# A change to a kernel

A Trainium2 kernel in raw Bass for eight cores. Each change is traced through the code before it is run; then its result is given, and at the end why.

## The inputs

From the reference program:

~~~python
kernel_name = 'mk_seq_postln_d1_jaxref_1024_f1c22a'
~~~

The reference program's inputs, by name, type and shape, before any split over the cores:

~~~text
L0_attn_src: float32 [2, 8192, 1024]
L0_attn_ln1_g: float32 [1024]
L0_attn_ln1_b: float32 [1024]
L0_attn_ln2_g: float32 [1024]
L0_attn_ln2_b: float32 [1024]
L0_attn_W1: float32 [1024, 4096]
L0_attn_b1: float32 [4096]
L0_attn_W2: float32 [4096, 1024]
L0_attn_b2: float32 [1024]
L0_ffn_Wg: float32 [8, 1024]
L0_ffn_bg: float32 [8]
L0_ffn_w1: float32 [8, 2048, 1024]
L0_ffn_w2: float32 [8, 1024, 1024]
~~~

## The kernel

This version passes the check below. Parts that the changes do not touch are left out, as marked.

~~~python
import numpy as np
import ml_dtypes
import concourse.bass as bass
import concourse.mybir as mybir
from concourse.bass_utils import run_bass_kernel_spmd
F32 = mybir.dt.float32
BF16 = mybir.dt.bfloat16
I32 = mybir.dt.int32
U32 = mybir.dt.uint32
AF = mybir.ActivationFunctionType
ALU = mybir.AluOpType
AX = mybir.AxisListType
NCORES = 8
T = 2048
HALO = 256
TH = T + 2 * HALO
D = 1024
DC = 8
H = 16
S = 8192
DFF = 4096
NHC = DFF // 128
NT = T // 128
NKT = TH // 128
NB = NT // 2
NU = NT * 8
E = 8
MDFF = 2048
LN_EPS = 1e-5
CAP = 640
CT = CAP // 128
CH = CAP // 2
NSLOT = E * CAP
ROW = 1088
BIG = 4096.0
W_CT = 512
W_F = 520
W_S = 528
W_T = 536
PRE = (0, 1, 2, 4, 6)
SBUF_BASE = 16512
SBUF_END = 229376 - 64
class Bump:
    def __init__(self, lo, hi):
        self.at, self.hi = lo, hi
    def take(self, nbytes):
        o = (self.at + 31) // 32 * 32
        self.at = o + nbytes
        assert self.at <= self.hi, (self.at, self.hi)
        return o
class Builder:
    def __init__(self):
        nc = self.nc = bass.Bass("TRN2", target_bir_lowering=False)
        assert nc.sbuf_base <= SBUF_BASE, nc.sbuf_base
        self.te, self.ve, self.se, self.sy, self.ge = nc.tensor, nc.vector, nc.scalar, nc.sync, nc.gpsimd
        self.n_own = 0
        self.r_slot = nc.gpsimd.to_reg(NSLOT - 1)
        self.r_tok = nc.gpsimd.to_reg(T - 1)
        self.dram()
        self.sbuf()
        self.sems()
        self.sp_attention()
        self.pool_attention()
# ... lines 64 to 72 left out
    def dram(self):
        nc = self.nc
        def ext(name, shape, dt=F32):
            return nc.dram_tensor(name, shape, dt, kind="ExternalInput").ap()
# ... lines 77 to 79 left out
        self.d_w2 = ext("w2", [DFF, D])
        self.d_b1T = ext("b1T", [128, NHC])
        self.d_rows = ext("rows", [5, D])
        self.d_bg = ext("bg", [1, E])
# ... lines 84 to 91 left out
        self.d_out = nc.dram_tensor("out", [T, D], F32, kind="ExternalOutput").ap()
        self.d_y = nc.dram_tensor("y_d", [T, D], F32, kind="Internal").ap()
        self.d_acc = nc.dram_tensor("acc_d", [T, D], F32, kind="Internal").ap()
        self.d_pw1 = nc.dram_tensor("pw1_d", [len(PRE), 128, DC, MDFF], BF16, kind="Internal").ap()
        self.d_pw2 = nc.dram_tensor("pw2_d", [len(PRE), 128, DC, D], BF16, kind="Internal").ap()
        self.d_xg = nc.dram_tensor("xg_d", [NSLOT, ROW // 2], I32, kind="Internal").ap()
    def sbuf(self):
        nc = self.nc
        def at(name, shape, dt, off):
            return nc.alloc_sbuf_tensor_at(name, shape, dt, offset=off).ap()
        cb = Bump(SBUF_BASE, SBUF_BASE + 4352)
        def con(name, shape, dt):
            n = int(np.prod(shape[1:])) * (2 if dt == BF16 else 4)
            return at(name, shape, dt, cb.take(n))
# ... lines 106 to 111 left out
        self.BG = con("bg_s", [128, E], F32)
        self.B1T = con("b1t_s", [128, NHC], F32)
        self.MISC = con("misc_s", [128, 48], F32)
        self.VONES = con("vones_s", [128, NKT], BF16)
# ... lines 116 to 125 left out
        self.ST = [con(f"st{k}_s", [128, 12], F32) for k in range(4)]
        self.MV = [con(f"mv{k}_s", [128, 2], F32) for k in range(4)]
        self.VE = [con(f"vee{k}_s", [128, 1], F32) for k in range(4)]
        self.RS = [con(f"rs{k}_s", [128, 1], F32) for k in range(4)]
        self.RD = [con(f"rd{k}_s", [128, 6], F32) for k in range(2)]
        g = self.G = {}
# ... lines 132 to 150 left out
        RO = W2O + 65536
        self.W1 = at("w1_s", [128, DC, DFF], BF16, W1O)
        self.W2 = at("w2_s", [128, NHC, D], BF16, W2O)
        nb = Bump(RO, SBUF_END)
        u01 = nb.take(2 * 4096)
# ... lines 156 to 160 left out
        RA = nb.at
# ... lines 162 to 165 left out
        x = Bump(W2O + 49152, W2O + 65536)
        self.ES = at("es", [128, 4, 1280], BF16, x.take(4 * 2560))
        self.TMP = at("tmpa", [128, 2, 384], F32, x.take(2 * 1536))
        self.ONESF = at("onesf_s", [1, 128], F32, x.take(512))
        self.IDENTF = at("identf_s", [128, 128], F32, x.take(512))
        b = Bump(RA, SBUF_END)
        u23 = b.take(2 * 4096)
        self.U = [at("u0", [128, D], F32, u01), at("u1", [128, D], F32, u01 + 4096),
                  at("u2", [128, D], F32, u23), at("u3", [128, D], F32, u23 + 4096)]
        self.HQ = at("hq", [128, NHC, 256], BF16, b.take(16384))
        self.UT = at("ut", [128, DC, 256], BF16, b.take(4096))
        self.G2 = at("g2_s", [128, D], F32, b.take(4096))
        self.B2F = at("b2f_s", [3, D], F32, u23 + 4096)
        self.B2R = at("b2r_s", [3, D], BF16, b.take(2048))
        self.B2L = at("b2l_s", [128, D], F32, b.take(4096))
        self.SB = [at(f"sb{k}", [128, D], F32, b.take(4096)) for k in range(2)]
        self.HII = [at(f"hi{k}", [128, ROW // 2], I32, b.take(ROW * 2)) for k in range(2)]
        self.HI = [x.bitcast(BF16) for x in self.HII]
        self.LO = at("lo", [128, D], BF16, b.take(2048))
        self.HT = at("ht", [128, DC, 128], BF16, b.take(2048))
        self.W1E = [at(f"w1e{k}", [128, DC, MDFF], BF16, W1O + 32768 * k) for k in range(2)]
        self.W2E = [at(f"w2e{k}", [128, DC, D], BF16, W2O + 16384 * k) for k in range(2)]
        w = Bump(W2O + 32768, W2O + 65536)
        self.XT = [at(f"xt{k}", [128, DC, CAP], BF16, w.take(DC * CAP * 2)) for k in range(2)]
        self.AB = at("ab", [128, DC, CAP], BF16, w.take(DC * CAP * 2))
        c = Bump(RO, SBUF_END)
        self.XGI = [at(f"xgs{k}", [128, CT, ROW // 2], I32, c.take(CT * ROW * 2)) for k in range(2)]
        self.GA = [at(f"ga{k}", [128, D], F32, c.take(4096)) for k in range(8)]
        self.OS = [at(f"os{k}", [128, D], F32, c.take(4096)) for k in range(3)]
        self.SG = [at(f"sg{k}", [128, CAP], BF16, c.take(CAP * 2)) for k in range(2)]
        self.XGS = [x.bitcast(BF16) for x in self.XGI]
        self.XGF = [x.bitcast(F32) for x in self.XGI]
        f = Bump(RO, SBUF_END)
        self.FX = at("fx", [128, 4, D], BF16, f.take(8192))
        self.FY = at("fy", [128, 4, D], F32, f.take(16384))
        self.FXT = at("fxt", [128, DC, 512], BF16, f.take(8192))
        self.FA = at("fa", [128, DC, 512], BF16, f.take(8192))
        self.FSG = at("fsg", [128, 512], BF16, f.take(1024))
        self.FO = at("fo", [128, D], F32, f.take(4096))
        self.PS = nc.alloc_psum_tensor("ps", [128, 8, 512], F32).ap()
        self.PSB = self.PS.bitcast(BF16)
    def sems(self):
        sem = self.nc.alloc_semaphore
        self.c_key = [sem(f"c_key{k}") for k in range(7)]
        self.c_row = [sem(f"c_row{k}") for k in range(6)]
        self.c_ident, self.c_const, self.c_ffc, self.c_b2, self.c_g2 = (
            sem("c_" + x) for x in ("ident", "const", "ffc", "b2", "g2"))
        self.c_w1, self.c_w2, self.c_init = sem("c_w1"), sem("c_w2"), sem("c_init")
        self.c_y = [sem(f"c_y{k}") for k in range(3)]
        self.c_u = [sem(f"c_u{k}") for k in range(4)]
        self.c_acc = [sem(f"c_acc{k}") for k in range(4)]
        self.c_res = [sem(f"c_res{k}") for k in range(2)]
        self.c_sc = [sem(f"c_sc{k}") for k in range(2)]
        self.c_pw = [sem(f"c_pw{k}") for k in range(len(PRE))]
        self.c_e1 = [sem(f"c_e1{k}") for k in range(2)]
        self.c_e2 = [sem(f"c_e2{k}") for k in range(2)]
        self.c_d1 = [sem(f"c_d1{k}") for k in range(2)]
        self.c_d2 = [sem(f"c_d2{k}") for k in range(2)]
        self.c_xg = [sem(f"c_xg{k}") for k in range(2)]
        self.c_ga = [sem(f"c_ga{k}") for k in range(8)]
        self.c_gs = [sem(f"c_gs{k}") for k in range(8)]
        self.c_os = [sem(f"c_os{k}") for k in range(3)]
        self.v_own = sem("v_own")
        self.t_max, self.v_max = sem("t_max"), sem("v_max")
        self.t_s4, self.t_s, self.s_p, self.v_mask, self.t_pv = (
            sem(x) for x in ("t_s4", "t_s", "s_p", "v_mask", "t_pv"))
        self.v_div, self.v_y, self.p_val = sem("v_div"), sem("v_y"), sem("p_val")
        self.v_var = [sem(f"v_var{k}") for k in range(3)]
        self.p_rs = [sem(f"p_rs{k}") for k in range(3)]
        self.v_u, self.s_ub, self.t_ut, self.s_ut = (sem(x) for x in ("v_u", "s_ub", "t_ut", "s_ut"))
        self.v_hii, self.v_b2, self.p_res = sem("v_hii"), sem("v_b2"), sem("p_res")
        self.t_h, self.s_h, self.t_ff, self.t_q = (sem(x) for x in ("t_h", "s_h", "t_ff", "t_q"))
        self.v_ff, self.v_res, self.v_x = sem("v_ff"), sem("v_res"), sem("v_x")
        self.s_hi, self.v_lo, self.t_hi, self.s_hiT, self.t_gh, self.t_lo, self.s_loT, self.t_g = (
            sem(x) for x in ("s_hi", "v_lo", "t_hi", "s_hiT", "t_gh", "t_lo", "s_loT", "t_g"))
        self.v_df, self.s_ex, self.v_ind, self.t_cnt, self.v_cum, self.v_slot = (
            sem(x) for x in ("v_df", "s_ex", "v_ind", "t_cnt", "v_cum", "v_slot"))
        self.v_flag, self.p_zero = sem("v_flag"), sem("p_zero")
        self.t_xt, self.s_xt, self.v_xt = sem("t_xt"), sem("s_xt"), sem("v_xt")
        self.t_gate, self.t_up, self.s_silu, self.v_ab, self.t_o = (
            sem(x) for x in ("t_gate", "t_up", "s_silu", "v_ab", "t_o"))
        self.v_acc, self.v_mvar, self.p_mrs, self.v_out = (sem(x) for x in ("v_acc", "v_mvar", "p_mrs", "v_out"))
    def own(self, ins):
        self.n_own += 1
        ins.then_inc(self.v_own, 1)
        self.ve.wait_ge(self.v_own, self.n_own)
    def preload_set(self, name):
        from concourse.hw_specs import get_activation_tables
        names = list(get_activation_tables(self.nc.m.arch).keys())
        self.se.add_instruction(mybir.InstLoadActFuncSet(
            name=self.nc.get_next_instruction_name(), act_func_set_id=names.index(name),
            ins=[], outs=[]))
    def stats(self, k, src, var_ready):
        ve = self.ve
        ve.bn_stats(self.ST[k][:, 0:6], src[:, 0:512])
        self.own(ve.bn_stats(self.ST[k][:, 6:12], src[:, 512:1024]))
        self.own(ve.bn_aggr(self.MV[k], self.ST[k]))
        ve.tensor_scalar_add(self.VE[k], self.MV[k][:, 1:2], LN_EPS).then_inc(var_ready, 1)
    def rstd(self, k, ready):
        self.ge.tensor_tensor(self.RS[k], self.VE[k], self.MH, ALU.pow).then_inc(ready, 1)
    def sp_attention(self):
        sy = self.sy
        sy.dma_start(out=self.IDENT, in_=self.d_ident).then_inc(self.c_ident, 16)
        sy.dma_start(out=self.VONES, in_=self.d_vones).then_inc(self.c_const, 16)
        sy.dma_start(out=self.TRI, in_=self.d_tri).then_inc(self.c_const, 16)
# ... lines 271 to 291 left out
    def load_row(self, kt):
        self.sy.dma_start(out=self.SF[:, kt % 6],
                          in_=self.d_srcP[128 * kt:128 * kt + 128, :]).then_inc(self.c_row[kt % 6], 16)
    def load_u(self, t):
        sy = self.sy
        sy.wait_ge(self.c_y[t % 3], 16 * (t // 3 + 1))
        sy.dma_start(out=self.U[t % 4], in_=self.d_y[128 * t:128 * t + 128, :]).then_inc(self.c_u[t % 4], 16)
    def pool_attention(self):
        ge = self.ge
# ... lines 301 to 309 left out
        for i in range(NT):
            if i + 5 < NKT:
                if i >= 2:
                    ge.wait_ge(self.t_pv, 8 * (i - 1))
                self.build_v(i + 5)
            if i >= 1 and i + 6 < NKT:
                ge.wait_ge(self.t_s, 8 * i)
                self.load_key(i + 6)
# ... lines 318 to 325 left out
    def load_key(self, kt):
        self.ge.dma_start(out=self.SRCB[:, kt % 7], in_=self.d_srcTB[kt]).then_inc(self.c_key[kt % 7], 16)
    def build_v(self, kt):
        ge, sl = self.ge, kt % 7
        ge.wait_ge(self.c_row[kt % 6], 16 * (kt // 6 + 1))
        ge.tensor_copy(self.VTOK[:, sl, :, 64:65], self.VONES[:, kt:kt + 1].unsqueeze(1).broadcast_to([128, H, 1]))
        ge.tensor_copy(self.VTOK[:, sl, :, 0:64],
                       self.SF[:, kt % 6].rearrange("p (h d) -> p h d", h=H)).then_inc(self.p_val, 1)
    def load_w(self, i):
        if i < 8:
            r = self.d_w1.rearrange("(c p) n -> p c n", p=128)
            self.ge.dma_start(out=self.W1[:, i, :], in_=r[:, i, :]).then_inc(self.c_w1, 16)
        else:
            j = 4 * (i - 8)
            r = self.d_w2.rearrange("(c p) n -> p c n", p=128)
            self.ge.dma_start(out=self.W2[:, j:j + 4, :], in_=r[:, j:j + 4, :]).then_inc(self.c_w2, 16)
    def act_attention(self):
        se = self.se
        self.preload_set("exp_and_others")
        se.wait_ge(self.v_max, 4)
        for n in range(NU):
            b0 = 3 * (n % 2)
            se.wait_ge(self.t_s, n + 1)
            if n >= 4:
                se.wait_ge(self.t_pv, n - 3)
            src = bass.AP(self.PS.tensor, self.PS.offset + 512 * b0, [[4096, 128], [896, 2], [1, 640]])
            se.activation(self.ES[:, n % 4, :].rearrange("p (h k) -> p h k", h=2), src, AF.Exp,
                          bias=self.NEGM).then_inc(self.s_p, 1)
    def pe_attention(self):
        te, PS = self.te, self.PS
# ... lines 356 to 371 left out
        te, PS = self.te, self.PS
# ... lines 373 to 390 left out
    def pe_values(self, n):
        te, PS = self.te, self.PS
        i, hp = divmod(n, 8)
        g = 3 * i + hp // 3
        if hp == 0:
            te.wait_ge(self.p_val, i + 5)
        if hp % 3 == 0 and g >= 2:
            te.wait_ge(self.v_div, g - 1)
        te.wait_ge(self.v_mask, n + 1)
# ... lines 400 to 406 left out
    def dve_attention(self):
        ve, PS = self.ve, self.PS
# ... lines 409 to 422 left out
        for n in range(NU + 4):
            if 1 <= n < NU + 1:
                self.dve_mask(n - 1)
            if n >= 4 and n % 8 in (6, 1, 3):
                self.dve_divide(n - 4)
            if n == NU - 12:
# ... lines 429 to 436 left out
    def dve_mask(self, n):
        tri = self.TRI.unsqueeze(1).broadcast_to([128, 2, 2, 128])
        e = bass.AP(self.ES.tensor, self.ES.offset + (n % 4) * 1280, [[5120, 128], [640, 2], [512, 2], [1, 128]])
        self.ve.wait_ge(self.s_p, n + 1)
        self.ve.tensor_mul(e, e, tri).then_inc(self.v_mask, 1)
    def dve_divide(self, n):
        ve = self.ve
# ... lines 444 to 457 left out
    def affine(self, t):
        ve, k, u = self.ve, t % 2, self.U[t % 4]
        self.own(ve.scalar_tensor_tensor(u, u, self.MV[k][:, 0:1], self.G1, ALU.subtract, ALU.mult))
        ve.wait_ge(self.p_rs[0], t + 1)
        ve.scalar_tensor_tensor(u, u, self.RS[k], self.B1, ALU.mult, ALU.add).then_inc(self.v_u, 1)
    def sp_ffn(self):
        sy = self.sy
        self.attention_done(sy)
        self.rows_stored(sy)
        sy.dma_start(out=self.B2F, in_=self.d_rows[4:5, :].broadcast_to([3, D])).then_inc(self.c_b2, 16)
# ... lines 468 to 485 left out
    def attention_done(self, eng):
        eng.wait_ge(self.t_pv, NU)
        eng.wait_ge(self.s_p, NU)
        eng.wait_ge(self.v_y, 3 * NT)
        eng.wait_ge(self.v_u, 2)
    def rows_stored(self, eng):
        for t in range(NT - 3, NT):
            eng.wait_ge(self.c_y[t % 3], 16 * (t // 3 + 1))
    def load_res(self, t):
        self.sy.dma_start(out=self.SB[t % 2], in_=self.d_srcP[HALO + 128 * t:HALO + 128 * t + 128, :]
                          ).then_inc(self.c_res[t % 2], 16)
    def sp_post(self, t):
        sy = self.sy
        sy.wait_ge(self.v_x, t + 1)
        sy.dma_start(out=self.d_acc[128 * t:128 * t + 128, :], in_=self.U[t % 4]).then_inc(self.c_acc[t % 4], 16)
        if t + 2 < NT:
            sy.wait_ge(self.v_res, t + 1)
            self.load_res(t + 2)
    def pool_ffn(self):
        ge = self.ge
# ... lines 506 to 532 left out
    def pool_res(self, t):
        ge = self.ge
        ge.wait_ge(self.c_res[t % 2], 16 * (t // 2 + 1))
        ge.tensor_add(self.SB[t % 2], self.SB[t % 2], self.B2L).then_inc(self.p_res, 1)
    def pool_prep(self, t):
        self.ge.wait_ge(self.v_var[0], t + 1)
        self.rstd(t % 2, self.p_rs[0])
    def pool_post(self, t):
        ge = self.ge
        ge.wait_ge(self.v_var[1], t + 1)
        self.rstd(2 + t % 2, self.p_rs[1])
        ge.wait_ge(self.v_var[2], t + 1)
        self.rstd(2 + t % 2, self.p_rs[2])
        if t + 2 < NT:
            self.pool_res(t + 2)
    def precast(self, n):
        x, part = divmod(n, 3)
        if part < 2:
            lo = 4 * part
            out = self.d_pw1[x][:, lo:lo + 4, :]
            in_ = self.d_mw1[PRE[x]].rearrange("(c p) n -> p c n", p=128)[:, lo:lo + 4, :]
        else:
            out, in_ = self.d_pw2[x], self.d_mw2[PRE[x]].rearrange("(c p) n -> p c n", p=128)
        self.ge.dma_start(out=out, in_=in_).then_inc(self.c_pw[x], 16)
    def scatter(self, t):
        ge = self.ge
        ge.wait_ge(self.v_slot, t + 1)
        ge.wait_ge(self.s_hi, t + 1)
        ge.wait_ge(self.c_init, 16)
        for a in range(2):
            ge.indirect_dma_start(
                out=self.d_xg, out_offset=bass.IndirectOffsetOnAxis(ap=self.SI[t % 2][:, a:a + 1], axis=0),
                in_=self.HII[t % 2], in_offset=None, bounds_check=self.r_slot, oob_is_err=False
            ).then_inc(self.c_sc[t % 2], 16)
    def act_ffn(self):
        se = self.se
        self.attention_done(se)
        for t in (0, 1):
            self.act_cast(t)
            self.act_ut(t)
        se.wait_ge(self.v_hii, 3)
        se.wait_ge(self.c_ffc, 112)
        se.dma_start(out=self.d_xg.rearrange("(t p) c -> p t c", p=128),
                     in_=self.HII[1].unsqueeze(1).broadcast_to([128, NSLOT // 128, ROW // 2])
                     ).then_inc(self.c_init, 16)
        for b in range(NB):
            pa, pb, ta = 2 * b - 2, 2 * b - 1, 2 * b
            for hc in range(NHC):
                n = b * NHC + hc
                se.wait_ge(self.t_h, n + 1)
                se.activation(self.HQ[:, hc, :], self.PS[:, n % 2, 0:256], AF.Relu,
                              bias=self.B1T[:, hc:hc + 1]).then_inc(self.s_h, 1)
                if b == 0:
                    continue
                if hc == 1:
                    self.act_hiT(pa)
                if hc == 4:
                    self.act_loT(pa)
                if hc == 7:
                    self.act_gate(pa)
                if hc == 12:
                    self.act_hi(pb)
                if hc == 14:
                    self.act_hiT(pb)
                if hc == 17:
                    self.act_loT(pb)
                if hc == 20:
                    self.act_gate(pb)
            if b + 1 < NB:
                self.act_cast(ta + 2)
                se.wait_ge(self.t_h, NHC * (b + 1))
                self.act_ut(ta + 2)
                self.act_cast(ta + 3)
                self.act_ut(ta + 3)
            self.act_hi(ta)
        self.act_hiT(NT - 2)
        self.act_loT(NT - 2)
        self.act_gate(NT - 2)
        self.act_hi(NT - 1)
# ... lines 612 to 614 left out
    def act_cast(self, t):
        se = self.se
        se.wait_ge(self.v_u, t + 1)
        if t > 0:
            se.wait_ge(self.t_ut, t)
        se.copy(self.UBF, self.U[t % 4]).then_inc(self.s_ub, 1)
    def act_ut(self, t):
        se, c = self.se, 128 * (t % 2)
        se.wait_ge(self.t_ut, t + 1)
        se.copy(self.UT[:, :, c:c + 128],
                self.PSB[:, 3, :].rearrange("p (c n) -> p c n", c=DC)).then_inc(self.s_ut, 1)
    def act_hi(self, t):
        se = self.se
        se.wait_ge(self.v_x, t + 1)
        if t >= 2:
            se.wait_ge(self.c_sc[t % 2], 32 * ((t - 2) // 2 + 1))
        if t % 2:
            se.wait_ge(self.c_init, 16)
        se.copy(self.HI[t % 2][:, 0:D], self.U[t % 4]).then_inc(self.s_hi, 1)
    def act_hiT(self, t):
        se = self.se
        se.wait_ge(self.t_hi, t + 1)
        if t > 0:
            se.wait_ge(self.t_g, t)
        se.copy(self.HT, self.PSB[:, 3, :].rearrange("p (c n) -> p c n", c=DC)).then_inc(self.s_hiT, 1)
    def act_loT(self, t):
        se = self.se
        se.wait_ge(self.t_lo, t + 1)
        se.wait_ge(self.t_gh, t + 1)
        se.copy(self.HT, self.PSB[:, 3, :].rearrange("p (c n) -> p c n", c=DC)).then_inc(self.s_loT, 1)
    def act_gate(self, t):
        self.se.wait_ge(self.v_df, t + 1)
        self.se.activation(self.G["ex"], self.G["df"], AF.Exp).then_inc(self.s_ex, 1)
    def pe_ffn(self):
        te, PS = self.te, self.PS
        self.attention_done(te)
        for t in (0, 1):
            te.wait_ge(self.s_ub, t + 1)
            if t == 1:
                te.wait_ge(self.s_ut, 1)
            self.pe_turn(self.UBF, self.t_ut)
        te.wait_ge(self.c_w1, 128)
        for b in range(NB):
            pa, pb, ta, tb = 2 * b - 2, 2 * b - 1, 2 * b, 2 * b + 1
            te.wait_ge(self.s_ut, tb + 1)
            for hc in range(NHC):
                n = b * NHC + hc
                if n >= 2:
                    te.wait_ge(self.s_h, n - 1)
                for dc in range(DC):
                    mm = te.matmul(PS[:, n % 2, 0:256], self.W1[:, dc, 128 * hc:128 * hc + 128], self.UT[:, dc, :],
                                   start=(dc == 0), stop=(dc == DC - 1))
                mm.then_inc(self.t_h, 1)
                if b == 0:
                    continue
                if hc == 1:
                    self.pe_hi(pa)
                if hc == 4:
                    self.pe_lo(pa)
                if hc == 7:
                    self.pe_gate(pa)
                if hc == 12:
                    self.pe_count(pa)
                if hc == 14:
                    self.pe_hi(pb)
                if hc == 17:
                    self.pe_lo(pb)
                if hc == 20:
                    self.pe_gate(pb)
                if hc == 24:
                    self.pe_count(pb)
            te.wait_ge(self.c_w2, 128)
            te.wait_ge(self.v_b2, 1)
            for k, t in enumerate((ta, tb)):
                if t >= 2:
                    te.wait_ge(self.v_ff, t - 1)
                for hf in range(2):
                    te.matmul(PS[:, 4 + 2 * k + hf, :], self.ONESB[0:3, :], self.B2R[:, 512 * hf:512 * hf + 512],
                              start=True, stop=False)
                for hc in range(NHC):
                    te.wait_ge(self.s_h, b * NHC + hc + 1)
                    for hf in range(2):
                        mm = te.matmul(PS[:, 4 + 2 * k + hf, :], self.HQ[:, hc, 128 * k:128 * k + 128],
                                       self.W2[:, hc, 512 * hf:512 * hf + 512], start=False, stop=(hc == NHC - 1))
                    if t == NT - 1 and hc in (7, 15):
                        mm.then_inc(self.t_q, 1)
                    if k == 0 and b + 1 < NB and hc in (8, 22):
                        x = ta + 2 if hc == 8 else ta + 3
                        te.wait_ge(self.s_ub, x + 1)
                        if hc == 8 and b > 0:
                            te.wait_ge(self.s_loT, pb + 1)
                        else:
                            te.wait_ge(self.s_ut, x)
                        self.pe_turn(self.UBF, self.t_ut)
                    if t == NT - 1 and hc == 25:
                        self.pe_hi(ta)
                    if t == NT - 1 and hc == 28:
                        self.pe_lo(ta)
                mm.then_inc(self.t_ff, 1)
        self.pe_gate(NT - 2)
        self.pe_count(NT - 2)
        self.pe_hi(NT - 1)
        self.pe_lo(NT - 1)
        self.pe_gate(NT - 1)
        self.pe_count(NT - 1)
    def pe_turn(self, src, done):
        for dc in range(DC):
            mm = self.te.matmul(self.PSB[:, 3, 128 * dc:128 * dc + 128], src[:, 128 * dc:128 * dc + 128], self.IDENT,
                                is_transpose=True, start=True, stop=True)
        mm.then_inc(done, 1)
    def pe_hi(self, t):
        te = self.te
        te.wait_ge(self.s_hi, t + 1)
        if t > 0:
            te.wait_ge(self.s_loT, t)
        if t + 2 < NT:
            te.wait_ge(self.s_ut, min(t // 2 * 2 + 4, NT))
        self.pe_turn(self.HI[t % 2], self.t_hi)
    def pe_lo(self, t):
        te = self.te
        te.wait_ge(self.s_hiT, t + 1)
        if t > 0:
            te.wait_ge(self.v_cum, t)
        for dc in range(DC):
            mm = te.matmul(self.PS[:, 2, 0:16], self.HT[:, dc, :], self.WGC[:, dc, :], start=(dc == 0), stop=False)
        mm.then_inc(self.t_gh, 1)
        te.wait_ge(self.v_lo, t + 1)
        self.pe_turn(self.LO, self.t_lo)
    def pe_gate(self, t):
        te = self.te
        te.wait_ge(self.s_loT, t + 1)
        for dc in range(DC):
            mm = te.matmul(self.PS[:, 2, 0:8], self.HT[:, dc, :], self.WGC[:, dc, 0:8], start=False,
                           stop=(dc == DC - 1))
        mm.then_inc(self.t_g, 1)
    def pe_count(self, t):
        te = self.te
        te.wait_ge(self.v_ind, t + 1)
        te.matmul(self.PS[:, 2, 16:24], self.SUT, self.G["ind"], start=True, stop=True)
        te.matmul(self.PS[:, 2, 24:32], self.ONESB, self.G["ind"], start=False, stop=True,
                  skip_group_check=True).then_inc(self.t_cnt, 1)
    def dve_ffn(self):
        ve = self.ve
# ... lines 758 to 768 left out
        for k in range(3):
            self.own(ve.tensor_copy(lo, self.B2F))
            m = self.MISC[0:3, 16 + k:17 + k]
            if k == 0:
                ve.tensor_scalar(self.B2R, lo, m, None, ALU.mult)
            else:
                ve.scalar_tensor_tensor(self.B2R, lo, m, self.B2R, ALU.mult, ALU.add)
# ... lines 776 to 780 left out
        for b in range(NB):
            pa, pb, ta = 2 * b - 2, 2 * b - 1, 2 * b
            if b > 0:
                self.dve_post(pb)
                self.dve_gate(pa)
                self.dve_count(pa)
                self.dve_lo(pb)
                self.dve_gate(pb)
            if b + 1 < NB:
                self.dve_prep(ta + 2)
            if b > 0:
                self.dve_count(pb)
            if b + 1 < NB:
                self.dve_prep(ta + 3)
# ... lines 795 to 802 left out
    def dve_prep(self, t):
        self.ve.wait_ge(self.c_u[t % 4], 16 * (t // 4 + 1))
        self.stats(t % 2, self.U[t % 4], self.v_var[0])
        self.affine(t)
    def dve_post(self, t):
        ve = self.ve
# ... lines 809 to 811 left out
        ve.wait_ge(self.s_ub, t + 1)
        ve.tensor_add(u, u, self.PS[:, b:b + 2, :].rearrange("p b n -> p (b n)")).then_inc(self.v_ff, 1)
        ve.wait_ge(self.v_ff, t + 1)
        self.stats(k, u, self.v_var[1])
        self.own(ve.scalar_tensor_tensor(u, u, self.MV[k][:, 0:1], self.G2, ALU.subtract, ALU.mult))
        ve.wait_ge(self.p_rs[1], t + 1)
        ve.wait_ge(self.p_res, t + 1)
        ve.scalar_tensor_tensor(u, u, self.RS[k], self.SB[t % 2], ALU.mult, ALU.add).then_inc(self.v_res, 1)
        ve.wait_ge(self.v_res, t + 1)
        self.stats(k, u, self.v_var[2])
        ve.wait_ge(self.p_rs[2], t + 1)
        ve.tensor_scalar(u, u, self.MV[k][:, 0:1], self.RS[k], ALU.subtract, ALU.mult).then_inc(self.v_x, 1)
    def dve_lo(self, t):
        ve = self.ve
        ve.wait_ge(self.s_hi, t + 1)
        if t > 0:
            ve.wait_ge(self.t_lo, t)
        ve.tensor_sub(self.LO, self.U[t % 4], self.HI[t % 2][:, 0:D]).then_inc(self.v_lo, 1)
    def dve_gate(self, t):
        ve, g, PS = self.ve, self.G, self.PS
# ... lines 832 to 841 left out
        ve.tensor_tensor(g["mm"][:, 0:1], g["ixf"][:, 0:1], g["ixf"][:, 1:2], ALU.min)
        self.own(ve.tensor_tensor(g["mm"][:, 1:2], g["ixf"][:, 0:1], g["ixf"][:, 1:2], ALU.max))
# ... lines 844 to 852 left out
        ve.tensor_scalar(hii[:, W_F:W_F + 16].rearrange("p (a e) -> p a e", a=2), g["ohm"],
                         self.MISC[:, 32 + t:33 + t], BIG, ALU.mult, ALU.add)
        ve.tensor_scalar(hii[:, W_T:W_T + 1], self.MISC[:, 32 + t:33 + t], BIG, None, ALU.add)
        ve.wait_ge(self.s_ex, t + 1)
        self.own(ve.tensor_scalar_add(g["df"], g["ex"], 1.0))
# ... lines 858 to 862 left out
    def dve_count(self, t):
        ve, g, PS = self.ve, self.G, self.PS
        ve.wait_ge(self.t_cnt, t + 1)
        self.own(ve.tensor_add(g["sl"], PS[:, 2, 16:24], self.BASEC))
        ve.tensor_add(self.BASEC, PS[:, 2, 24:32], self.BASEC).then_inc(self.v_cum, 1)
        self.own(ve.tensor_mul(g["so"], g["oh"], g["sl"].unsqueeze(1).broadcast_to([128, 2, E])))
        self.own(ve.tensor_reduce(g["sf"], g["so"], AX.X, ALU.add))
        ve.tensor_copy(self.SI[t % 2], g["sf"]).then_inc(self.v_slot, 1)
    def moe(self):
        nc, ve, g = self.nc, self.ve, self.G
        self.preload_set("silu_and_others")
        sy = self.sy
        sy.wait_ge(self.t_h, NB * NHC)
        for e in (0, 1):
            self.sp_w1e(e)
# ... lines 878 to 883 left out
        self.own(ve.tensor_reduce(g["df"], g["sl"], AX.X, ALU.max))
        ve.tensor_scalar(self.FLAG, g["df"], float(CAP), None, ALU.is_gt).then_inc(self.v_flag, 1)
        for eng in (self.te, ve, self.se, sy, self.ge):
            eng.wait_ge(self.v_flag, 1)
# ... lines 888 to 904 left out
    def ffn_done(self, eng):
        eng.wait_ge(self.t_ff, NT)
        eng.wait_ge(self.v_cum, NT)
        eng.wait_ge(self.s_loT, NT)
        for k in range(2):
            eng.wait_ge(self.c_sc[k], 16 * NT)
        for k in range(4):
            eng.wait_ge(self.c_acc[k], 4 * NT)
    def sp_w1e(self, e):
        x = PRE.index(e)
        self.sy.wait_ge(self.c_pw[x], 48)
        self.sy.dma_start(out=self.W1E[e % 2], in_=self.d_pw1[x]).then_inc(self.c_e1[e % 2], 16)
    def sp_w2e(self, e):
        self.sy.dma_start(out=self.W2E[e % 2], in_=self.d_pw2[PRE.index(e)]).then_inc(self.c_e2[e % 2], 16)
    def sp_experts(self):
        sy = self.sy
        self.ffn_done(sy)
        self.load_xg(0)
        self.load_xg(1)
        for e in range(2, E):
            if e in PRE:
                sy.wait_ge(self.t_up, DC * (e - 1))
                self.sp_w1e(e)
                sy.wait_ge(self.t_o, CT * (e - 1))
                self.sp_w2e(e)
            sy.wait_ge(self.t_xt, CT * (e - 1))
            sy.wait_ge(self.v_acc, CT * (e - 1))
            for gi in range(CT * (e - 2), CT * (e - 1)):
                sy.wait_ge(self.c_gs[gi % 8], 16 * (gi // 8 + 1))
                sy.wait_ge(self.c_os[gi % 3], 16 * (gi // 3 + 1))
            self.load_xg(e)
    def load_xg(self, e):
        self.sy.dma_start(
            out=self.XGI[e % 2], in_=self.d_xg[CAP * e:CAP * e + CAP, :].rearrange("(t p) c -> p t c", p=128)
        ).then_inc(self.c_xg[e % 2], 16)
    def pool_experts(self):
        ge = self.ge
        self.ffn_done(ge)
        for k in range(8):
            ge.memset(self.GA[k], 0.0).then_inc(self.p_zero, 1)
        ge.wait_ge(self.p_zero, 8)
        for e in range(E):
            k = e % 2
            ge.wait_ge(self.c_xg[k], 16 * (e // 2 + 1))
            for t in range(CT):
                gi = CT * e + t
                if e >= 1:
                    p = CT * (e - 1) + t
                    if t == 0:
                        for x in range(p, p + CT):
                            ge.wait_ge(self.c_gs[x % 8], 16 * (x // 8 + 1))
                if gi >= 8:
                    ge.wait_ge(self.v_out, gi - 7)
                ge.indirect_dma_start(
                    out=self.GA[gi % 8], out_offset=None, in_=self.d_acc,
                    in_offset=bass.IndirectOffsetOnAxis(ap=self.XGI[k][:, t, W_T:W_T + 1], axis=0),
                    bounds_check=self.r_tok, oob_is_err=False).then_inc(self.c_ga[gi % 8], 16)
            if 1 <= e < E - 1 and e + 1 not in PRE:
                ge.wait_ge(self.t_o, CT * e)
                ge.dma_start(out=self.W2E[1 - k], in_=self.d_mw2[e + 1].rearrange("(c p) n -> p c n", p=128)
                             ).then_inc(self.c_d2[1 - k], 16)
            load = e + 2 < E and e + 2 not in PRE
            for t in range(CT):
                gi = CT * e + t
                ge.wait_ge(self.v_mvar, gi + 1)
                self.rstd(gi % 4, self.p_mrs)
                ge.wait_ge(self.v_acc, gi + 1)
                ge.indirect_dma_start(
                    out=self.d_acc,
                    out_offset=bass.IndirectOffsetOnAxis(ap=self.XGI[k][:, t, W_F + e:W_F + e + 1], axis=0),
                    in_=self.GA[gi % 8], in_offset=None, bounds_check=self.r_tok, oob_is_err=False
                ).then_inc(self.c_gs[gi % 8], 16)
                if load and t < 4:
                    if t == 0:
                        ge.wait_ge(self.t_up, DC * (e + 1))
                    ge.dma_start(
                        out=self.W1E[k][:, 2 * t:2 * t + 2, :],
                        in_=self.d_mw1[e + 2].rearrange("(c p) n -> p c n", p=128)[:, 2 * t:2 * t + 2, :]
                    ).then_inc(self.c_d1[k], 16)
                if t > 0:
                    self.pool_out(gi - 1)
            self.pool_out(CT * e + CT - 1)
        for k in range(3):
            ge.wait_ge(self.c_os[k], 16 * len(range(k, E * CT, 3)))
        for k in range(8):
            ge.wait_ge(self.c_gs[k], 16 * len(range(k, E * CT, 8)))
    def pool_out(self, gi):
        ge, (e, t) = self.ge, divmod(gi, CT)
        ge.wait_ge(self.v_out, gi + 1)
        ge.indirect_dma_start(
            out=self.d_out,
            out_offset=bass.IndirectOffsetOnAxis(ap=self.XGI[e % 2][:, t, W_S + e:W_S + e + 1], axis=0),
            in_=self.OS[gi % 3], in_offset=None, bounds_check=self.r_tok, oob_is_err=False
        ).then_inc(self.c_os[gi % 3], 16)
    def pe_experts(self):
        te, PS = self.te, self.PS
        self.ffn_done(te)
        na = nb = 0
        for t in range(CT):
            if t == 2:
                te.wait_ge(self.s_xt, 1)
            if t == 3:
                te.wait_ge(self.v_xt, 1)
            if t == 4:
                te.wait_ge(self.s_xt, 2)
            self.pe_xt(0, t, nb)
            nb += 1
        for e in range(E):
            k = e % 2
            self.wait_w1(e)
            te.wait_ge(self.s_xt, 3 + CT * e)
            te.wait_ge(self.v_xt, 2)
            for j in range(DC):
                n = DC * e + j
                ba, bb = 2 * (na % 2), 4 + 2 * (nb % 2)
                na, nb = na + 1, nb + 1
                if j >= 2:
                    te.wait_ge(self.s_silu, n - 1)
                elif e >= 1:
                    te.wait_ge(self.v_acc, CT * e - 1 + j)
                for dc in range(DC):
                    for x in range(2):
                        mm = te.matmul(PS[:, ba + x, 0:CH], self.W1E[k][:, dc, 128 * j:128 * j + 128],
                                       self.XT[k][:, dc, CH * x:CH * x + CH], start=(dc == 0), stop=(dc == DC - 1))
                mm.then_inc(self.t_gate, 1)
                if j >= 2:
                    te.wait_ge(self.v_ab, n - 1)
                for dc in range(DC):
                    for x in range(2):
                        mm = te.matmul(PS[:, bb + x, 0:CH], self.W1E[k][:, dc, 1024 + 128 * j:1024 + 128 * j + 128],
                                       self.XT[k][:, dc, CH * x:CH * x + CH], start=(dc == 0), stop=(dc == DC - 1))
                mm.then_inc(self.t_up, 1)
            self.wait_w2(e)
            for t in range(CT):
                gi = CT * e + t
                ba = 2 * (na % 2)
                na += 1
                if t < 2:
                    te.wait_ge(self.s_silu, DC * e + 7 + t)
                else:
                    te.wait_ge(self.v_acc, gi - 1)
                for f in range(DC):
                    te.wait_ge(self.v_ab, DC * e + f + 1)
                    for hf in range(2):
                        mm = te.matmul(PS[:, ba + hf, :], self.AB[:, f, 128 * t:128 * t + 128],
                                       self.W2E[k][:, f, 512 * hf:512 * hf + 512], start=(f == 0), stop=(f == DC - 1))
                mm.then_inc(self.t_o, 1)
                if e + 1 < E:
                    if t < 2:
                        te.wait_ge(self.v_ab, DC * e + 7 + t)
                    else:
                        te.wait_ge(self.s_xt, 3 + CT * e + t - 1)
                    self.pe_xt(e + 1, t, nb)
                    nb += 1
    def wait_w1(self, e):
        if e in PRE:
            self.te.wait_ge(self.c_e1[e % 2], 16 * len([x for x in PRE if x <= e and x % 2 == e % 2]))
        else:
            self.te.wait_ge(self.c_d1[e % 2], 64 * len([x for x in range(e + 1) if x not in PRE and x % 2 == e % 2]))
    def wait_w2(self, e):
        if e in PRE:
            self.te.wait_ge(self.c_e2[e % 2], 16 * len([x for x in PRE if x <= e and x % 2 == e % 2]))
        else:
            self.te.wait_ge(self.c_d2[e % 2], 16 * len([x for x in range(e + 1) if x not in PRE and x % 2 == e % 2]))
    def pe_xt(self, e, t, nb):
        te, bank = self.te, 4 + 2 * (nb % 2)
        te.wait_ge(self.c_xg[e % 2], 16 * (e // 2 + 1))
        if t == 0 and e >= 2:
            te.wait_ge(self.t_up, DC * (e - 1))
        for dc in range(DC):
            mm = te.matmul(self.PSB[:, bank, 128 * dc:128 * dc + 128], self.XGS[e % 2][:, t, 128 * dc:128 * dc + 128],
                           self.IDENT, is_transpose=True, start=True, stop=True)
        mm.then_inc(self.t_xt, 1)
    def act_experts(self):
        se = self.se
# ... lines 1080 to 1097 left out
                for t in range(CT):
                    self.act_xt(e + 1, t, nb)
                    nb += 1
    def act_xt(self, e, t, nb):
        self.se.wait_ge(self.t_xt, CT * e + t + 1)
        self.se.copy(self.XT[e % 2][:, :, 128 * t:128 * t + 128],
                     self.PSB[:, 4 + 2 * (nb % 2), :].rearrange("p (c n) -> p c n", c=DC)).then_inc(self.s_xt, 1)
    def dve_experts(self):
        ve, PS = self.ve, self.PS
        self.ffn_done(ve)
        for t in (1, 3):
            ve.wait_ge(self.t_xt, t + 1)
            ve.tensor_copy(self.XT[0][:, :, 128 * t:128 * t + 128],
                           self.PSB[:, 6, :].rearrange("p (c n) -> p c n", c=DC)).then_inc(self.v_xt, 1)
        na, nb = 0, CT
        for e in range(E):
            k = e % 2
            for j in range(DC):
                n = DC * e + j
                bb = 4 + 2 * (nb % 2)
                na, nb = na + 1, nb + 1
                ve.wait_ge(self.s_silu, n + 1)
                ve.wait_ge(self.t_up, n + 1)
                if j == 0 and e >= 1:
                    ve.wait_ge(self.t_o, CT * e)
                ve.tensor_mul(self.AB[:, j, :].rearrange("p (x n) -> p x n", x=2),
                              self.SG[n % 2].rearrange("p (x n) -> p x n", x=2),
                              PS[:, bb:bb + 2, 0:CH]).then_inc(self.v_ab, 1)
            for t in range(CT):
                gi = CT * e + t
                ba, ga, q = 2 * (na % 2), self.GA[gi % 8], gi % 4
                na, nb = na + 1, nb + (e + 1 < E)
                ve.wait_ge(self.t_o, gi + 1)
                ve.wait_ge(self.c_ga[gi % 8], 16 * (gi // 8 + 1))
                ve.scalar_tensor_tensor(
                    ga, PS[:, ba:ba + 2, :].rearrange("p b n -> p (b n)"), self.XGF[k][:, t, W_CT + e:W_CT + e + 1], ga,
                    ALU.mult, ALU.add).then_inc(self.v_acc, 1)
                ve.wait_ge(self.v_acc, gi + 1)
                self.stats(q, ga, self.v_mvar)
                if t > 0:
                    self.dve_out(gi - 1)
            self.dve_out(CT * e + CT - 1)
    def dve_out(self, gi):
        ve, q = self.ve, gi % 4
        ve.wait_ge(self.p_mrs, gi + 1)
        if gi >= 3:
            ve.wait_ge(self.c_os[gi % 3], 16 * (gi // 3))
        ve.tensor_scalar(self.OS[gi % 3], self.GA[gi % 8], self.MV[q][:, 0:1], self.RS[q],
                         ALU.subtract, ALU.mult).then_inc(self.v_out, 1)
    def sem_dense(self):
        sem = self.nc.alloc_semaphore
        self.f_ld, self.f_st = sem("f_ld"), sem("f_st")
        self.f_tx, self.f_sx, self.f_th, self.f_ss, self.f_va, self.f_to, self.f_vy = (
            sem(x) for x in ("f_tx", "f_sx", "f_th", "f_ss", "f_va", "f_to", "f_vy"))
        self.f_var, self.f_rs, self.f_vo = sem("f_var"), sem("f_rs"), sem("f_vo")
    def pool_dense(self):
        ge = self.ge
        self.ffn_done(ge)
        ge.wait_ge(self.t_h, NB * NHC)
        for k in range(2):
            ge.wait_ge(self.c_e1[k], 16)
            ge.wait_ge(self.c_e2[k], 16)
        n = 0
        for c in range(4):
            rows = self.d_acc[512 * c:512 * c + 512, :].rearrange("(t p) n -> p t n", p=128)
            if c > 0:
                ge.wait_ge(self.f_to, 32 * c)
                ge.wait_ge(self.f_vo, 4 * c)
                ge.wait_ge(self.f_st, 64 * c)
            ge.dma_start(out=self.FX, in_=rows).then_inc(self.f_ld, 16)
            n += 1
            ge.wait_ge(self.f_ld, 16 * n)
            ge.dma_start(out=self.FY, in_=rows).then_inc(self.f_ld, 16)
            n += 1
            ge.wait_ge(self.f_ld, 16 * n)
            for e in range(E):
# ... lines 1174 to 1187 left out
    def pe_dense(self):
        te, PS = self.te, self.PS
        self.ffn_done(te)
        for c in range(4):
            te.wait_ge(self.f_ld, 16 * (18 * c + 2))
            for t in range(4):
                if c or t:
                    te.wait_ge(self.f_sx, 4 * c + t)
                for dc in range(DC):
                    mm = te.matmul(self.PSB[:, 0, 128 * dc:128 * dc + 128], self.FX[:, t, 128 * dc:128 * dc + 128],
                                   self.IDENT, is_transpose=True, start=True, stop=True)
                mm.then_inc(self.f_tx, 1)
            te.wait_ge(self.f_sx, 4 * c + 4)
            for e in range(E):
# ... lines 1202 to 1205 left out
                for j in range(DC):
                    if j:
                        te.wait_ge(self.f_va, DC * ce + j)
                    for x in range(2):
                        for dc in range(DC):
                            mm = te.matmul(PS[:, x, :], self.W1E[0][:, dc, 1024 * x + 128 * j:1024 * x + 128 * j + 128],
                                           self.FXT[:, dc, :], start=(dc == 0), stop=(dc == DC - 1))
                    mm.then_inc(self.f_th, 1)
                te.wait_ge(self.f_va, DC * ce + DC)
# ... lines 1215 to 1224 left out
        se = self.se
# ... lines 1226 to 1238 left out
    def dve_dense(self):
        ve, PS = self.ve, self.PS
        self.ffn_done(ve)
        for c in range(4):
# ... lines 1243 to 1256 left out
            for t in range(4):
# ... lines 1258 to 1260 left out
                if c or t:
                    ve.wait_ge(self.f_st, 16 * (4 * c + t))
                ve.tensor_scalar(self.FO, y, self.MV[0][:, 0:1], self.RS[0], ALU.subtract,
                                 ALU.mult).then_inc(self.f_vo, 1)
    def sp_dense(self):
        sy = self.sy
        self.ffn_done(sy)
        for n in range(16):
            sy.wait_ge(self.f_vo, n + 1)
            sy.dma_start(out=self.d_out[128 * n:128 * n + 128, :], in_=self.FO).then_inc(self.f_st, 16)
        sy.wait_ge(self.f_st, 256)
_NC_CACHE = {}
def get_nc():
    if "nc" not in _NC_CACHE:
        _NC_CACHE["nc"] = Builder().nc
    return _NC_CACHE["nc"]
def make_inputs(core, X):
# ... lines 1278 to 1285 left out
    vones = inside.reshape(NKT, 128).T.astype(np.float32).astype(bf)
    k = np.arange(128)[:, None]
    q = np.arange(128)[None, :]
    tri = np.stack([(k >= q), (k <= q)], axis=1).astype(np.float32).astype(bf)
    misc = np.zeros((128, 48), np.float32)
    misc[:, 0:16] = np.tile(np.arange(8), 2)[None, :]
    misc[0:3, 16:19] = np.eye(3)
    misc[:, 24:32] = (np.arange(8) * CAP)[None, :]
    misc[:, 32:48] = np.arange(16)[None, :] * 128 + np.arange(128)[:, None] - BIG
    f = lambda n: np.asarray(X[n], np.float32)
    return {
# ... lines 1297 to 1299 left out
        "w2": np.ascontiguousarray(f("L0_attn_W2")),
        "b1T": np.ascontiguousarray(f("L0_attn_b1").reshape(NHC, 128).T),
        "rows": np.stack([f("L0_attn_ln1_g"), f("L0_attn_ln1_b"), f("L0_attn_ln2_g"), f("L0_attn_ln2_b"),
                          f("L0_attn_b2")]),
# ... lines 1304 to 1313 left out
def kernel(**inputs):
    nc = get_nc()
    in_maps = [make_inputs(c, inputs) for c in range(NCORES)]
    res = run_bass_kernel_spmd(nc, in_maps, core_ids=list(range(NCORES)))
    out = np.empty((2, S, D), np.float32)
    for c in range(NCORES):
        b, t0 = c // 4, 2048 * (c % 4)
        out[b, t0:t0 + T] = np.asarray(res.results[c]["out"])
    return out
~~~

## The check

Each version is built for the chip and then run in the instruction-level simulator with its race detector on. The run must end, and the outputs must be finite and agree with the reference within bounds. A version can fail by a data race, a semaphore race, a deadlock, NaN or inf, wrong values, a read of memory that it has not written, or a refusal by the build. The simulator fills memory that was never written with NaN and refuses most reads of bytes that still belong to an earlier tile.

## Change 1, to the kernel above

~~~diff
--- before.py
+++ after.py
@@ -32,6 +32,7 @@
 CH = CAP // 2
 NSLOT = E * CAP
 ROW = 1088
+NOS = 4
 BIG = 4096.0
 W_CT = 512
 W_F = 520
@@ -191,7 +192,7 @@
         c = Bump(RO, SBUF_END)
         self.XGI = [at(f"xgs{k}", [128, CT, ROW // 2], I32, c.take(CT * ROW * 2)) for k in range(2)]
         self.GA = [at(f"ga{k}", [128, D], F32, c.take(4096)) for k in range(8)]
-        self.OS = [at(f"os{k}", [128, D], F32, c.take(4096)) for k in range(3)]
+        self.OS = [at(f"os{k}", [128, D], F32, c.take(4096)) for k in range(NOS)]
         self.SG = [at(f"sg{k}", [128, CAP], BF16, c.take(CAP * 2)) for k in range(2)]
         self.XGS = [x.bitcast(BF16) for x in self.XGI]
         self.XGF = [x.bitcast(F32) for x in self.XGI]
@@ -224,7 +225,7 @@
         self.c_xg = [sem(f"c_xg{k}") for k in range(2)]
         self.c_ga = [sem(f"c_ga{k}") for k in range(8)]
         self.c_gs = [sem(f"c_gs{k}") for k in range(8)]
-        self.c_os = [sem(f"c_os{k}") for k in range(3)]
+        self.c_os = [sem(f"c_os{k}") for k in range(NOS)]
         self.v_own = sem("v_own")
         self.t_max, self.v_max = sem("t_max"), sem("v_max")
         self.t_s4, self.t_s, self.s_p, self.v_mask, self.t_pv = (
@@ -580,7 +581,7 @@
             for hc in range(NHC):
                 n = b * NHC + hc
                 se.wait_ge(self.t_h, n + 1)
-                se.activation(self.HQ[:, hc, :], self.PS[:, n % 2, 0:256], AF.Relu,
+                se.activation(self.HQ[:, hc, :], self.PS[:, n % 2, n // 2 % 2 * 256:n // 2 % 2 * 256 + 256], AF.Relu,
                               bias=self.B1T[:, hc:hc + 1]).then_inc(self.s_h, 1)
                 if b == 0:
                     continue
@@ -659,10 +660,11 @@
             te.wait_ge(self.s_ut, tb + 1)
             for hc in range(NHC):
                 n = b * NHC + hc
-                if n >= 2:
-                    te.wait_ge(self.s_h, n - 1)
+                if n >= 4:
+                    te.wait_ge(self.s_h, n - 3)
+                c = n // 2 % 2 * 256
                 for dc in range(DC):
-                    mm = te.matmul(PS[:, n % 2, 0:256], self.W1[:, dc, 128 * hc:128 * hc + 128], self.UT[:, dc, :],
+                    mm = te.matmul(PS[:, n % 2, c:c + 256], self.W1[:, dc, 128 * hc:128 * hc + 128], self.UT[:, dc, :],
                                    start=(dc == 0), stop=(dc == DC - 1))
                 mm.then_inc(self.t_h, 1)
                 if b == 0:
@@ -931,7 +933,7 @@
             sy.wait_ge(self.v_acc, CT * (e - 1))
             for gi in range(CT * (e - 2), CT * (e - 1)):
                 sy.wait_ge(self.c_gs[gi % 8], 16 * (gi // 8 + 1))
-                sy.wait_ge(self.c_os[gi % 3], 16 * (gi // 3 + 1))
+                sy.wait_ge(self.c_os[gi % NOS], 16 * (gi // NOS + 1))
             self.load_xg(e)
     def load_xg(self, e):
         self.sy.dma_start(
@@ -959,6 +961,8 @@
                     out=self.GA[gi % 8], out_offset=None, in_=self.d_acc,
                     in_offset=bass.IndirectOffsetOnAxis(ap=self.XGI[k][:, t, W_T:W_T + 1], axis=0),
                     bounds_check=self.r_tok, oob_is_err=False).then_inc(self.c_ga[gi % 8], 16)
+            if e >= 1:
+                self.pool_out(CT * e - 1)
             if 1 <= e < E - 1 and e + 1 not in PRE:
                 ge.wait_ge(self.t_o, CT * e)
                 ge.dma_start(out=self.W2E[1 - k], in_=self.d_mw2[e + 1].rearrange("(c p) n -> p c n", p=128)
@@ -983,9 +987,9 @@
                     ).then_inc(self.c_d1[k], 16)
                 if t > 0:
                     self.pool_out(gi - 1)
-            self.pool_out(CT * e + CT - 1)
-        for k in range(3):
-            ge.wait_ge(self.c_os[k], 16 * len(range(k, E * CT, 3)))
+        self.pool_out(CT * E - 1)
+        for k in range(NOS):
+            ge.wait_ge(self.c_os[k], 16 * len(range(k, E * CT, NOS)))
         for k in range(8):
             ge.wait_ge(self.c_gs[k], 16 * len(range(k, E * CT, 8)))
     def pool_out(self, gi):
@@ -994,8 +998,8 @@
         ge.indirect_dma_start(
             out=self.d_out,
             out_offset=bass.IndirectOffsetOnAxis(ap=self.XGI[e % 2][:, t, W_S + e:W_S + e + 1], axis=0),
-            in_=self.OS[gi % 3], in_offset=None, bounds_check=self.r_tok, oob_is_err=False
-        ).then_inc(self.c_os[gi % 3], 16)
+            in_=self.OS[gi % NOS], in_offset=None, bounds_check=self.r_tok, oob_is_err=False
+        ).then_inc(self.c_os[gi % NOS], 16)
     def pe_experts(self):
         te, PS = self.te, self.PS
         self.ffn_done(te)
@@ -1123,6 +1127,8 @@
                 ve.tensor_mul(self.AB[:, j, :].rearrange("p (x n) -> p x n", x=2),
                               self.SG[n % 2].rearrange("p (x n) -> p x n", x=2),
                               PS[:, bb:bb + 2, 0:CH]).then_inc(self.v_ab, 1)
+                if j == 0 and e >= 1:
+                    self.dve_out(CT * e - 1)
             for t in range(CT):
                 gi = CT * e + t
                 ba, ga, q = 2 * (na % 2), self.GA[gi % 8], gi % 4
@@ -1136,13 +1142,13 @@
                 self.stats(q, ga, self.v_mvar)
                 if t > 0:
                     self.dve_out(gi - 1)
-            self.dve_out(CT * e + CT - 1)
+        self.dve_out(CT * E - 1)
     def dve_out(self, gi):
         ve, q = self.ve, gi % 4
         ve.wait_ge(self.p_mrs, gi + 1)
-        if gi >= 3:
-            ve.wait_ge(self.c_os[gi % 3], 16 * (gi // 3))
-        ve.tensor_scalar(self.OS[gi % 3], self.GA[gi % 8], self.MV[q][:, 0:1], self.RS[q],
+        if gi >= NOS:
+            ve.wait_ge(self.c_os[gi % NOS], 16 * (gi // NOS))
+        ve.tensor_scalar(self.OS[gi % NOS], self.GA[gi % 8], self.MV[q][:, 0:1], self.RS[q],
                          ALU.subtract, ALU.mult).then_inc(self.v_out, 1)
     def sem_dense(self):
         sem = self.nc.alloc_semaphore
~~~

### Trace

1. Hunks in order.
- `NOS = 4` is a new constant.
- `self.OS` goes from 3 to 4 tiles of 4096 bytes in the `c` bump.
- `self.c_os` goes from 3 to 4 semaphores.
- `act_ffn`: the Relu reads `PS[:, n % 2, ...]` at column 0 or 256, chosen by `n // 2 % 2`.
- `pe_ffn`: the wait becomes `n >= 4: s_h >= n - 3`, and the matmul writes `c:c + 256`.
- `sp_experts`: the `c_os` wait uses NOS.
- `pool_experts`: the last `pool_out` of an expert moves behind the next expert's gathers. One trailing call remains, and the final waits use NOS.
- `pool_out`: slot and semaphore are taken modulo NOS.
- `dve_experts`: the last `dve_out` of an expert moves behind the next expert's `j == 0` multiply. One trailing call remains.
- `dve_out`: slot, wait and divisor use NOS.

2. Space for `OS`. The `c` bump takes XGI 2 × 10880 = 21760, GA 32768, OS 16384, SG 2 × 1280 = 2560. The sum is 73472 bytes from RO. The line that sets W1O is left out, so the absolute end cannot be formed. If W1O follows the 4352-byte constants at 20864, RO is 151936 and the end is 225408, below 229312. The printed part of the `b` bump alone takes 8192 + 55552 = 63744, plus lines left out. No failure can be shown here.

3. `OS` slots and `c_os`. Store gi uses slot gi % 4. `dve_out(4)` writes slot 0 after `c_os[0] >= 16 * (4 // 4) = 16`, which is store 0. `dve_out(22)` uses slot 2 and waits for 16 × 5 = 80; stores 2, 6, 10, 14, 18 make 80. `dve_out(39)` uses slot 3 and waits for 16 × 9 = 144; stores 3, 7, ..., 35 are nine. Could a later store's increments meet an earlier wait? Store gi+4 on Pool waits `v_out >= gi + 5`, and that `dve_out` had waited for store gi to complete. One store per semaphore is in flight. The end wait is `len(range(k, 40, 4))` = 10 per slot, 160. Closed.

4. Moved DVE block. `dve_out(5e - 1)` now follows the multiply for j = 0 of expert e. For e = 1 that is gi 4: GA[4], MV[0], RS[0], OS[0]. Do `stats` overwrite MV[0] first? The next q = 0 is gi = 8, in the t loop of expert 1, later on the same queue. RS[0] is rewritten by `rstd` only after `v_mvar >= 9`, incremented by the stats of gi 8, behind `dve_out(4)`. `dve_out` order on DVE remains 4, 5, 6, so the counts of `v_out` keep their meaning. At gi = 39 the trailing call follows the e loop. Nothing is skipped.

5. Moved Pool block and deadlock. For e = 1 Pool gathers gi 5 to 9; gi 8 waits `v_out >= 1`, gi 9 waits 2. Both come from expert 0. For e = 4, gi = 24 waits 17, while 19 outputs precede the deferred one. Then `pool_out(19)` waits `v_out >= 20`, which needs the DVE multiply n = 32, hence PE gate and up of expert 4. Does that PE work need anything behind this Pool call? W1 of expert 4 comes from SP and was waited for earlier. For e = 5, W1 was issued by Pool in expert 3's second loop. PE's `v_acc >= CT * e - 1 + j` asks at most 5e, satisfied by DVE before the deferred output. W2 of e + 1 behind it is used only in expert e + 1. No cycle appears there. Part of `act_experts` is left out, so its silu waits are not read.

6. SP side. `load_xg(2)` waits for the stores of gi 0 to 4. Store 4 now issues in Pool's expert 1, after gathers that need only `load_xg(1)`, and after the multiply n = 8. PE needs `c_xg` for expert 2 only at the t loop of expert 1, after the gate and up matmuls. The wait is met, and the same wait keeps XGI[0] alive while store 4 reads its indices. GA[4] is next gathered at gi = 12, which waits `v_out >= 5`. That is the deferred output of gi 4, so the read is done. Closed.

7. The FFN hidden layer. Banks and columns by n: n = 0 bank 0 columns 0–255; n = 1 bank 1 columns 0–255; n = 2 bank 0 columns 256–511; n = 3 bank 1 columns 256–511; n = 4 bank 0 columns 0–255. Bytes: matmul 4 waits `s_h >= 1`, so Relu 0 has finished reading its columns. Matmul 35 waits for 32, Relu 31; it is also bank 1 columns 256–511. Byte reuse is ordered.

8. The accumulate bits: does `start=(dc == 0)` of n = 2 harm n = 0? It clears the bits of all of bank 0, not the data. Group 0 ended with its dc = 7 matmul, earlier in TensorE's program order, and the skill says matmuls complete in that order. No later matmul adds to group 0. The data stay right.

9. Bank use by two engines. What orders Relu 0, a read of bank 0, against matmul 2, a write of bank 0? Before, `te.wait_ge(self.s_h, n - 1)` at n = 2 asked for s_h = 1, exactly Relu 0. Now n = 2 has no wait at all. ACT waits `t_h >= 1`, set at the end of matmul group 0, and PE proceeds through group 1 into group 2 without looking at s_h. At n = 10 PE asks `s_h >= 7`, so Relus 0 to 6 are done; Relu 8, reading bank 0 columns 0–255, is unordered with group 10 writing bank 0 columns 256–511. At n = 255 the wait is 252, Relu 251; Relu 253 on bank 1 is unordered. All 128 partitions are used, so every quadrant is shared.

10. Does column separation make that safe? The Trainium skill's PSUM page says that a TensorE write and a ScalarE read in one bank and quadrant collide even at disjoint columns, with an error notification and wrong reads; the guard must be by bank and quadrant. Does another wait cover it? Within a block's hidden-layer `hc` loop the other PE waits are at hc 1, 4, 7 and so on, for particular tiles, and in that loop of block 0 there are none after `c_w1` and `s_ut`. Group 2 of block 0 is therefore free of any order after Relu 0.

11. Can they overlap in time? A group is 8 matmuls of 256 columns, about 0.85 µs warm, and a Relu of 256 columns takes about 0.5 µs, so in plain stretches ACT usually finishes during group n − 1. From block 1, though, ACT inserts `act_hiT` at hc 1 and `act_hi` at hc 12, 1024-element copies of over 1 µs with waits on other engines. Then Relu hc 2 can be late while PE runs group hc 4 in the same bank. The unordered pair becomes a real overlap.

12. Weighing. The output rotation traces clean: slot counts, lifetimes and queue orders close. The fault is in the hidden layer: the relaxed `s_h` wait lets PE write one half of a bank while ACT reads the other half, from n = 2 on. It is met in the FFN, before any expert code. The forecast is a PSUM bank conflict reported as a data race; the remaining doubt is whether the detector counts disjoint columns of one bank, since the values themselves would come out right.

Verdict before the run: it fails with a data race (chance of passing: 27 in 100).

### Result

The version failed with a data race.

~~~text
PsumBankConflict: PSUM bank conflict (core 0): Activation READ(ps) and the earlier PE WRITE(ps) both use PSUM bank 0, partitions 0-31, and nothing orders them: the earlier instruction is PE instruction #2603 and engine Activation is only synchronized with PE instructions through #2587.
Prior Instruction I-5713 :  PE Matmult out=[dt.float32@ps_set+256:[[4096, 128], [1, 256]]] in=[dt.bfloat16@ut_118_set+1792:[[2048, 128], [1, 256]], dt.bfloat16@w1_s_101_set+28928:[[32768, 128], [1, 128]]] start_tensor_calc=False stop_tensor_calc=True tile_size=(128, 128) tile_position=(0, 0)  update:S[t_h]++1
Current Instruction I-4896 : ACT Activation out=[dt.bfloat16@hq_117_set:[[8192, 128], [1, 256]]] in=[dt.float32@ps_set:[[4096, 128], [1, 256]], dt.float32@b1t_s_54_set:[[32, 128], [1, 1]], 1, 0] func=ActivationFunctionType.Relu  update:S[s_h]++1
~~~

## Trying a fix

Step 9 found this. PE #2603 is the last matmul of hc 2 (`w1_s` +28928 = 7 × 4096 + 256, `ps` +256); ACT reads hc 0's columns and knows PE only through #2587, sixteen matmuls earlier. No bank is spare, so the per-bank wait must return.

~~~diff
--- before.py
+++ after.py
@@ -661,6 +661,6 @@
             for hc in range(NHC):
                 n = b * NHC + hc
-                if n >= 4:
-                    te.wait_ge(self.s_h, n - 3)
+                if n >= 2:
+                    te.wait_ge(self.s_h, n - 1)
                 c = n // 2 % 2 * 256
                 for dc in range(DC):
~~~

Group n now starts only after Relu n - 2, the last reader of its bank, whichever half is used; Relu n still waits for `t_h`. The wait is the passing kernel's, so it adds no cycle. The alternating halves and the four `OS` slots stay. The main risk is a fault in the moved expert outputs, which the first run never reached; their counts traced closed, but part of `act_experts` is left out. Chance of passing: 90 in 100.

The patched version passed the check.

The pass confirms that the restored wait removes the bank conflict, and it showed no second fault in the new output order; the patched version was not run on a chip. The fault is cured, but "No bank is spare" is too broad: banks 4 and 5 are free between the `v_ff` read of tile `pa` and the bias matmuls, so "must" is too strong. Given up is PE's four-group lead: the alternating halves stay without a use.

## Why change 1 failed

The deciding rule, from the check's message and the Trainium skill's PSUM page, is that accesses by two engines must be ordered per bank and 32-partition quadrant, disjoint columns included. Before the change, `te.wait_ge(self.s_h, n - 1)` gave that order, since group n waited for Relu n - 2, the last reader of its bank.

By that page an overlap on a chip raises `PSUM_COLLISION` and makes reads return wrong data; this was not run there.

The trace in hindsight. Steps 9 and 10 decided it, and both hold: no wait at n = 2, and a guard needed by bank.

False or loose steps:
- Step 2, "The printed part of the `b` bump alone": that bump's printed takes come to 55552. The other 8192 is `u01`, taken from `nb`, so 63744 is the printed total from RO.
- Step 6, "gathers that need only `load_xg(1)`": they also wait for `c_gs` of gi 0 to 4, and gi 8 and 9 for `v_out` 1 and 2, as step 5 says of the latter.
- Step 11, "From block 1, though", is true of the inserted copies but too narrow. The reported pair lies in block 0: #2603 is sixteen instructions after #2587, and in a later block the eight transposes of `pe_hi(pa)` would stand between them as well. There ACT still waits for `v_hii` and `c_ffc` before Relu 0. The message asks only whether the pair is ordered.
- Step 12, "the values themselves would come out right": on a chip that is false for an overlap, as step 10 had reported.

The failure settles that the detector counts disjoint columns of one bank. The patched version's pass bears out that the four `OS` tiles fit and that the moved output calls neither deadlock nor race in the simulator, points that steps 2 and 5 had left open on left-out lines.

To carry over. When a PSUM double buffer is deepened by splitting a bank into column halves, check that each matmul group is still ordered against every other engine's access to that bank in the quadrants it writes, not merely to its own columns.
